# A change to a kernel

A Trainium2 kernel in raw Bass. Each change is traced through the code before it is run; then its result is given, and at the end why.

## The inputs

The reference program's inputs, by name, type and shape:

~~~text
x: float32 [4, 512, 512]
ctx_2048: float32 [4, 1601, 512]
L0_xattn_Wq: float32 [512, 512]
L0_xattn_bq: float32 [512]
L0_xattn_Wkv: float32 [512, 1024]
L0_xattn_bkv: float32 [1024]
L0_xattn_Wp: float32 [512, 512]
L0_xattn_bp: float32 [512]
L0_ffn_ln_w: float32 [512]
L0_ffn_ln_b: float32 [512]
L0_ffn_W1: float32 [2048, 512]
L0_ffn_b1: float32 [2048]
L0_ffn_W2: float32 [512, 2048]
L0_ffn_b2: float32 [512]
~~~

## The kernel

This version passes the check below. Parts that the changes do not touch are left out, as marked.

~~~python
import math
from contextlib import ExitStack
import concourse.bass as bass
from concourse import mybir
F32 = mybir.dt.float32
BF16 = mybir.dt.bfloat16
FP16 = mybir.dt.float16
I32 = mybir.dt.int32
I16 = mybir.dt.int16
I8 = mybir.dt.int8
U16 = mybir.dt.uint16
U8 = mybir.dt.uint8
ALU = mybir.AluOpType
ACT = mybir.ActivationFunctionType
AX = mybir.AxisListType
ds = bass.ds
P = 128
BANK = 512
ROUND = 1.5 * 2.0 ** 23
EPS = 1e-5
TINY_SCALE = 1e-8
MX = 32
BIAS_ROWS = 96
MX_FLOOR = 2.0 ** -119
class Steps:
    def __init__(self, eng, sem, base=0):
        self.eng, self.sem, self.value = eng, sem, base
    def then_wait(self, ins):
        ins.then_inc(self.sem, 1)
        self.value = self.value + 1
        self.eng.wait_ge(self.sem, self.value)
class Phase:
# ... lines 33 to 39 left out
    def sb(self, name, shape, dt=F32):
        return self.stack.enter_context(self.nc.sbuf_tensor(f"{self.name}_{name}", shape, dt))
    def ps(self, name, shape, dt=F32):
        return self.stack.enter_context(self.nc.psum_tensor(f"{self.name}_{name}", shape, dt))
    def sem(self, name):
        return self.stack.enter_context(self.nc.semaphore(f"{self.name}_{name}"))
    def block(self):
        return self.stack.enter_context(self.nc.Block())
def over(ap, n):
    return ap.unsqueeze(2).to_broadcast([ap.shape[0], ap.shape[1], n])
def make_identities(nc, ident, identf):
    with Phase(nc, "ident") as ph:
# ... lines 52 to 54 left out
        def _(pool):
            for m in (ident, identf):
                nc.gpsimd.memset(m[:], 0.0).then_inc(cleared, 1)
            pool.wait_ge(cleared, 2)
            for m in (ident, identf):
# ... lines 60 to 62 left out
WORDS = 13
def prepare(nc, A, ident, identf, arena, scales, v_scale, q_dram, k_dram, v_dram, weights):
    K, T, C, F, H, HD = A.K, A.T, A.C, A.F, A.H, A.HD
    CC, FC = C // P, F // P
    KT, QT = -(-K // P), T // P
    FULL, REST = K // P, K % P
    PAIRS = FULL // 2
    assert KT == FULL + 1 and FULL % 2 == 0
    BYTE_TILES = 2 * WORDS
# ... lines 72 to 80 stand in the diff
        return t // 2 + t % 2 * WORDS if t < BYTE_TILES else t
# ... lines 82 to 88 stand in the diff
    mid, lo, b_parts = (late_places(BIAS_FIRST + (F + C) + i * (F + C) // 2, (F + C) // 2, BF16)[0:BIAS_ROWS]
                        for i in range(3))
    assert BIAS_FIRST + (F + C) * 5 // 2 <= W_FIRST
    w = [late_places(W_FIRST + i * PIECE, PIECE) for i in range(2)]
    wq8 = late_places(W_FIRST + 2 * PIECE, PIECE // 4, I8)
    wi = late_places(W_FIRST + 2 * PIECE + PIECE // 4, PIECE // 2, BF16)
    assert W_FIRST + 2 * PIECE + PIECE * 3 // 4 <= KT * C
    with Phase(nc, "p") as ph:
        wkv = ph.sb("wkv", [P, CC, 2 * C])
# ... lines 98 to 105 stand in the diff
        k8 = ph.sb("k8", [P, C], I8)
        kq = ph.sb("kq", [P, C])
        rest1 = ph.sb("rest1", [P, C])
        vabs = ph.sb("vabs", [P, C])
# ... lines 110 to 122 stand in the diff
        v8 = ctx_words[:, 0:HEAD // 2].bitcast(I8).rearrange("p (u t d) -> p u t d", u=2, d=HD)
# ... lines 124 to 136 stand in the diff
        steps_sem, set_up = ph.sem("vector_steps"), ph.sem("set_up")
        cT_ready, cT_copied = ph.sem("cT_ready"), ph.sem("cT_copied")
        k_ready, k_taken, v_ready, v_taken = (ph.sem(n) for n in ("k_ready", "k_taken", "v_ready", "v_taken"))
        kq_ready, hi_ready, rest_ready, mid_ready, lo_ready = (
            ph.sem(n) for n in ("kq_ready", "hi_ready", "rest_ready", "mid_ready", "lo_ready"))
        vabs_ready, vmax_done = ph.sem("vabs_ready"), ph.sem("vmax_done")
        kT_ready, kT_copied = ph.sem("kT_ready"), ph.sem("kT_copied")
# ... lines 144 to 152 stand in the diff
        v_stored = [ph.sem("even_v_stored"), ph.sem("odd_v_stored")]
        block = ph.block()
        def after_first(eng, sem, value):
            if value > 0:
                eng.wait_ge(sem, value)
        def rows(t):
            return REST if t == FULL else P
        def heads(ap):
            return ap.rearrange("p (h d) -> p h d", d=HD)
        def of_head(h):
            return v32[:, :, h * HD:(h + 1) * HD]
        def inverse_of(h, tiles):
            return inv_v[:, h * HD:(h + 1) * HD].unsqueeze(1).to_broadcast([P, tiles, HD])
        def piece_at(t, delay):
# ... lines 167 to 173 stand in the diff
                b = g % 3
                if g < PAIRS:
                    sp.dma_start(ctx[:, b], A.ctx[2 * g * P:2 * (g + 1) * P, :].rearrange(
                        "(i p) c -> p i c", p=P)).then_inc(c_loaded[b], 16)
                else:
                    sp.dma_start(ctx[0:REST, b, 0, :], A.ctx[FULL * P:K, :]).then_inc(c_loaded[b], 16)
            def load_piece(n):
                if n >= 2:
                    sp.wait_ge(w_bytes, n - 1)
                if n < PIECES // 2:
                    rows_of = A.w1[n * (PIECE // C) * P:(n + 1) * (PIECE // C) * P, :]
                    sp.dma_start(w[n % 2].rearrange("p (i c) -> p i c", c=C),
                                 rows_of.rearrange("(i p) c -> p i c", p=P)).then_inc(w_loaded[n % 2], 16)
                else:
                    i = n - PIECES // 2
                    sp.dma_start(w[n % 2], A.w2[i * P:(i + 1) * P, :]).then_inc(w_loaded[n % 2], 16)
            def store_piece(n):
                sp.wait_ge(w_copied, 2 * n + 2)
# ... lines 192 to 218 stand in the diff
                    store_keys(g - 1)
                if g >= 2 and g % 2 == 0 and g // 2 + 1 < PIECES:
# ... lines 221 to 238 stand in the diff
        def _(pool):
            def differences(t):
                r = rows(t)
                pool.wait_ge(hi_ready, t + 1)
                after_first(pool, mid_ready, t)
                after_first(pool, lo_ready, t)
                nc.gpsimd.tensor_tensor(rest1[0:r, :], kq[0:r, :], parts[0:r, 0, :], ALU.subtract).then_inc(rest_ready, 1)
                pool.wait_ge(mid_ready, t + 1)
                pool.wait_ge(rest_ready, t + 1)
                nc.gpsimd.tensor_tensor(parts[0:r, 2, :], rest1[0:r, :], parts[0:r, 1, :],
                                        ALU.subtract).then_inc(lo_ready, 1)
            for t in range(KT):
                differences(t)
            pool.wait_ge(vmax_done, KT + 1)
            nc.gpsimd.partition_all_reduce(v_scale[:], v_scale[:], P, bass.bass_isa.ReduceOp.max).then_inc(reduced, 1)
            pool.wait_ge(inv_ready, 1)
            for h in range(1, H, 2):
                for part in range(V_PARTS):
                    some = of_head(h)[:, part * KT // V_PARTS:(part + 1) * KT // V_PARTS, :]
# ... lines 258 to 285 stand in the diff
                last.then_inc(kT_ready, 1)
            def turn_weights(n, half):
                pe.wait_ge(wi_ready, n + 1)
                after_first(pe, w_copied, 2 * n + half)
                for i in range(8):
                    q = 8 * half + i
# ... lines 292 to 359 stand in the diff
                    place_of = stage[:, g % 2].rearrange("p n (k e) -> p n k e", e=2)[:, :, :, t % 2]
                else:
                    place_of = stage[:, g % 2, :, t % 2 * P:t % 2 * P + r]
                nc.scalar.activation(place_of[:, 0:8], ps_t[:, 0, :, 0:r], ACT.Copy)
                nc.scalar.activation(place_of[:, 8:12], ps_t[:, 1, 0:4, 0:r], ACT.Copy).then_inc(kT_copied, 1)
# ... lines 365 to 402 stand in the diff
                else:
                    act.wait_ge(v_scaled, V_PARTS * (h // 2 + 1))
                    after_first(act, v16_ready, h - 1)
                    nc.scalar.activation(v8[:, 1], of_head(h), ACT.Copy).then_inc(v_bytes, 1)
                    act.wait_ge(v_bytes, h // 2 + 1)
                after_first(act, v_stored[h % 2], 16 * (h // 2))
                nc.scalar.activation(v16[:, h % 2], v8[:, h % 2], ACT.Copy).then_inc(v16_ready, 1)
# ... lines 410 to 443 stand in the diff
                                                               ALU.mult, ALU.max))
                steps.then_wait(nc.vector.reciprocal(inv[0:r, :], kscale[0:r, :]))
                steps.then_wait(nc.vector.tensor_tensor(heads(k8[0:r, :]), heads(kf[0:r, :]),
                                                        over(inv[0:r, :], HD), ALU.mult))
                after_first(dve, rest_ready, t)
                nc.vector.tensor_tensor(heads(kq[0:r, :]), heads(k8[0:r, :]), over(kscale[0:r, :], HD),
                                        ALU.mult).then_inc(kq_ready, 1)
                dve.wait_ge(kq_ready, t + 1)
            def take_values(t):
                r = rows(t)
                if t == BIAS_TILE:
                    dve.wait_ge(b_stored, 16)
                if t == W_TILE:
                    dve.wait_ge(w_turned, 2 * PIECES)
                if t == FULL:
                    steps.then_wait(nc.vector.memset(v32[:, FULL, :], 0.0))
                dve.wait_ge(v_ready, t + 1)
                nc.vector.tensor_tensor(v32[0:r, place(t), :], ps_v[0:r, t % 2, :], bkv[0:r, C:2 * C],
                                        ALU.add).then_inc(v_taken, 1)
            def largest_value(t):
                r = rows(t)
                dve.wait_ge(vabs_ready, t + 1)
                dve.wait_ge(vmax_done, t + 1)
                nc.vector.tensor_tensor(v_scale[0:r, :], v_scale[0:r, :], vabs[0:r, :], ALU.max).then_inc(vmax_done, 1)
            blocks = lambda ap: ap.rearrange("p (b k) -> p b k", k=MX)
            def powers(n):
                dve.wait_ge(w_loaded[n % 2], n // 2 * 16 + 16)
                steps.then_wait(nc.vector.tensor_reduce(power[:], blocks(w[n % 2]), AX.X, ALU.max,
                                                        apply_absolute_value=True))
# ... lines 473 to 477 left out
            def weight_bytes(n):
                nc.vector.scalar_tensor_tensor(blocks(wq8), blocks(w[n % 2]), 32.0, over(inverse[:], MX),
                                               ALU.mult, ALU.mult).then_inc(w_bytes, 1)
            def weight_values(n):
                dve.wait_ge(w_bytes, n + 1)
                after_first(dve, w_turned, 2 * n)
                nc.vector.scalar_tensor_tensor(blocks(wi), blocks(wq8), 1.0 / 64.0, over(power[:], MX),
                                               ALU.mult, ALU.mult).then_inc(wi_ready, 1)
                dve.wait_ge(wi_ready, n + 1)
            def moments(t):
                if t % HALF_Q == 0:
                    dve.wait_ge(x_loaded[t // HALF_Q], 16)
                steps.then_wait(nc.vector.bn_stats(stats[:], x_tile(t)))
                steps.then_wait(nc.vector.bn_aggr(mv[:, t // HALF_Q, t % HALF_Q, :], stats[:]))
            def variances(i):
                nc.vector.tensor_scalar(var_eps[:, i, :], mv[:, i, :, 1], EPS, None, ALU.add).then_inc(var_ready, 1)
                dve.wait_ge(var_ready, i + 1)
            def deviations(i):
                a, r, v = rec[:, i, :], root[:, i, :], var_eps[:, i, :]
                dve.wait_ge(root_ready, i + 1)
                steps.then_wait(nc.vector.reciprocal(a, r))
                steps.then_wait(nc.vector.tensor_tensor(a, a, v, ALU.mult))
                steps.then_wait(nc.vector.tensor_tensor(a, a, r, ALU.add))
                steps.then_wait(nc.vector.tensor_scalar(a, a, 0.5, None, ALU.mult))
                steps.then_wait(nc.vector.reciprocal(rstd[:, i, :], a))
            def normalise(t):
                i, s = t // HALF_Q, t % HALF_Q
                nc.vector.tensor_scalar(x_tile(t), x_tile(t), mv[:, i, s, 0:1], rstd[:, i, s:s + 1],
                                        ALU.subtract, ALU.mult).then_inc(xn_ready, 1)
            nc.vector.memset(v_scale[:], 0.0).then_inc(vmax_done, 1)
            nc.vector.memset(floor[:], MX_FLOOR).then_inc(set_up, 1)
            nc.vector.memset(exponent[:], 0x7F800000).then_inc(set_up, 1)
            nc.vector.memset(b_parts, 0.0).then_inc(set_up, 1)
# ... lines 511 to 519 stand in the diff
                if piece_at(t, 1) is not None:
                    powers(piece_at(t, 1))
                if piece_at(t, 2) is not None:
# ... lines 523 to 577 stand in the diff
    ROWS = H * QT
    KT = -(-K // P)
    KP = KT * P
    FULL, REST = K // P, K % P
    PAIRS = ROWS // 2
# ... lines 583 to 590 left out
    V_PARTS = {1: (0, 13), 2: (13, 26), 3: (26, 39), 4: (39, KT)}
# ... lines 592 to 607 left out
    with Phase(nc, "a") as ph:
# ... lines 609 to 617 left out
        bias = ph.sb("bias", [P, 2])
# ... lines 619 to 633 left out
        def after_first(eng, sem, value):
            if not isinstance(value, int) or value > 0:
                eng.wait_ge(sem, value)
# ... lines 637 to 651 left out
        def _(pe):
            def scores(row, c, b, slot, q):
                after_first(pe, scores_taken, row * NCH + (c - 1))
                for n0 in range(0, size[c], BANK):
                    w = min(BANK, size[c] - n0)
                    last = nc.tensor.matmul(ps_s[:, b, n0:n0 + w], q,
# ... lines 658 to 660 left out
            def values(row, u, v_slot, part):
                lo, hi = V_PARTS[part]
# ... lines 663 to 667 left out
                for j in range(lo, hi):
                    last = nc.tensor.matmul(ps_o[:, u, 0:HD], nT[:, u, j, :], v_head[:, v_slot, j, :],
# ... lines 670 to 714 left out
        def _(act):
# ... lines 716 to 734 left out
            def exponent(row, u):
                act.wait_ge(bias_ready, row + 1)
                for half, out in enumerate((n8[:, u, :], n16[:, u, 0:K - HALF])):
                    after_first(act, turned[u][half], (row - u) * 8)
                    nc.scalar.activation(out, s_row[:, u, keys_of_half[half]], ACT.Exp, scale=row_scale[:, u, 0:1],
                                         bias=bias[:, u:u + 1],
# ... lines 741 to 800 left out
def finish(nc, A, identf, ident, arena, attn, zinv, v_scale, wp, vectors, wp_loaded, weights, out):
    T, C, F, H, HD = A.T, A.C, A.F, A.H, A.HD
    NT, CC, FC = T // P, C // P, F // P
# ... lines 804 to 816 left out
    parts = view((F + C) // 2, BF16)[0:BIAS_ROWS]
# ... lines 818 to 822 left out
    with Phase(nc, "f") as ph:
# ... lines 824 to 829 left out
        eps, half = ph.sb("eps", [P, 4]), ph.sb("half", [P, 4])
# ... lines 831 to 850 left out
        x_loaded = [ph.sem(f"x{i}_loaded") for i in range(4)]
        w1_loaded, w2_loaded, parts_loaded = ph.sem("w1_loaded"), ph.sem("w2_loaded"), ph.sem("parts_loaded")
        set_up, column_turned, column_ready, wp_scaled = (
            ph.sem(n) for n in ("set_up", "column_turned", "column_ready", "wp_scaled"))
# ... lines 855 to 865 left out
        def after_first(eng, sem, value):
            if value > 0:
                eng.wait_ge(sem, value)
# ... lines 869 to 925 left out
        def _(pe):
            def turn_heads(k):
# ... lines 928 to 931 left out
                for j in range(CC):
                    last = nc.tensor.transpose(ps_a[:, j, :], scaled[:, k % 2, j * P:(j + 1) * P], identf[:])
                last.then_inc(aT_ready, 1)
            def project(k):
                if k is None:
                    return
                pe.wait_ge(aT_copied, k + 1)
                after_first(pe, x1_ready, k)
                for j in range(CC):
                    last = nc.tensor.matmul(ps_p[:], aT[:, k % 2, j, :], wp[:, j, :],
                                            start=(j == 0), stop=(j == CC - 1))
                last.then_inc(p_ready, 1)
            def turn_hidden(k):
# ... lines 945 to 948 left out
                for j in range(CC):
                    last = nc.tensor.transpose(ps_h[:, j, :], hq[:, k % 2, j * P:(j + 1) * P], ident[:])
                last.then_inc(hT_ready, 1)
            def up(t):
# ... lines 953 to 955 left out
                for n in range(NB):
# ... lines 957 to 959 left out
                    for j in range(CC):
                        last = nc.tensor.matmul(ps_u[:, n % 2, :], hT[:, t % 2, j, :],
                                                w1[:, j, n * BANK:(n + 1) * BANK], start=False, stop=(j == CC - 1))
                    last.then_inc(up_ready, 1)
            def down(t):
# ... lines 965 to 967 left out
                for i in range(2):
                    after_first(pe, gT_copied, 2 * t + i - 1)
                    for j in range(8 * i, 8 * i + 8):
                        last = nc.tensor.transpose(ps_g[:, i, j - 8 * i, :], gq[:, t % 2, j * P:(j + 1) * P], ident[:])
# ... lines 972 to 974 left out
                for i in range(2):
                    pe.wait_ge(gT_copied, 2 * t + i + 1)
                    for j in range(8 * i, 8 * i + 8):
                        last = nc.tensor.matmul(ps_y[:], gT[:, t % 2, j, :], w2[:, j, :],
# ... lines 979 to 1057 left out
            def roots(i):
                act.wait_ge(var_ready, i + 1)
                nc.scalar.activation(root[:, i % 2, :], var_eps[:, i % 2, :], ACT.Sqrt).then_inc(root_ready, 1)
# ... lines 1061 to 1170 left out
def build(nc, A, out):
    T, K, C, F, H = A.T, A.K, A.C, A.F, A.H
    NT = T // P
    NK = -(-K // P)
    q_dram = nc.dram_tensor("q_transposed", (C, T), BF16, kind="Internal").ap()
# ... lines 1176 to 1180 left out
    with ExitStack() as stack:
        def sb(name, shape, dt=F32):
            return stack.enter_context(nc.sbuf_tensor(name, shape, dt))
        ident, identf = sb("ident", [P, P], BF16), sb("identf", [P, P])
        make_identities(nc, ident, identf)
        scales = sb("scales", [P, NT, H, 2])
        v_scale = sb("v_scale", [P, C])
        arena = sb("arena", [P, NK * C])
        prepare(nc, A, ident, identf, arena[:], scales, v_scale, q_dram, k_dram, v_dram, (w1_dram, w2_dram, bias_dram))
        with ExitStack() as attn_scope:
            attn = attn_scope.enter_context(nc.sbuf_tensor("attn", [P, NT, C], F32))
            zinv = attn_scope.enter_context(nc.sbuf_tensor("zinv", [P, H * NT], F32))
            wp = attn_scope.enter_context(nc.sbuf_tensor("wp", [P, C // P, C], F32))
# ... lines 1194 to 1203 left out
        self.ctx = t["ctx_2048"].rearrange("b t c -> (b t) c")
        self.wq, self.bq = t["L0_xattn_Wq"], t["L0_xattn_bq"]
        self.wkv, self.bkv = t["L0_xattn_Wkv"], t["L0_xattn_bkv"]
# ... lines 1207 to 1209 left out
        self.T, self.C = self.x.shape
        self.K = self.ctx.shape[0]
        self.F = self.w1.shape[0]
        self.H = 16
        self.HD = self.C // self.H
# ... lines 1215 to 1231 left out
~~~

## The check

Each version is built for the chip and then run in the instruction-level simulator with its race detector on. The run must end, and the outputs must be finite and agree with the reference within bounds. A version can fail by a data race, a semaphore race, a deadlock, NaN or inf, wrong values, a read of memory that it has not written, or a refusal by the build. The simulator fills memory that was never written with NaN and refuses most reads of bytes that still belong to an earlier tile.

## Change 1, to the kernel above

~~~diff
--- before.py
+++ after.py
@@ -72,9 +72,18 @@
     PIECE = 2048
     PIECES = 2 * F * C // P // PIECE
     B = PIECE // MX
-    X_TILE = 32
     V_PARTS = 3
     HALF_Q = QT // 2
+    FIRST_QUERY, SECOND_X = 22, 38
+    STATISTICS, PER_TILE = [10, 40], [1, 2]
+    ITEMS = []
+    for tile in range(KT):
+        ITEMS.append(("k", tile))
+        if FIRST_QUERY <= tile < FIRST_QUERY + QT and (tile - FIRST_QUERY) % 2 == 0:
+            ITEMS.append(("q", (tile - FIRST_QUERY) // 2))
+    ITEMS += [("q", t) for t in range(HALF_Q, QT)]
+    N = len(ITEMS)
+    item_of = {item: i for i, item in enumerate(ITEMS)}
     w1_dram, w2_dram, bias_dram = weights
     v32 = arena.rearrange("p (t c) -> p t c", c=C)
     def place(t):
@@ -82,7 +91,7 @@
     def late_places(first, words, dt=F32):
         v = arena[:, first:first + words]
         return v if dt == F32 else v.bitcast(dt)
-    BIAS_FIRST, BIAS_TILE = BYTE_TILES * C, BYTE_TILES
+    BIAS_FIRST, BIAS_TILE, BIAS_STEP = BYTE_TILES * C, BYTE_TILES, 4
     W_TILE = 39
     W_FIRST = W_TILE * C
     bias = late_places(BIAS_FIRST, F + C)[0:BIAS_ROWS]
@@ -98,8 +107,7 @@
         bkv = ph.sb("bkv", [P, 2 * C])
         wq = ph.sb("wq", [P, CC, C])
         bq = ph.sb("bq", [P, C])
-        x_first = ph.sb("x_first", [P, HALF_Q, C])
-        x_second = wkv[:].rearrange("p j n -> p (j n)").rearrange("p (t c) -> p t c", c=C)
+        x = ph.sb("x", [P, HALF_Q, C])
         ctx = ph.sb("ctx", [P, 3, 2, C])
         ctxT = ph.sb("ctxT", [P, 2, CC, P])
         kf = ph.sb("kf", [P, C])
@@ -110,13 +118,14 @@
         parts = ph.sb("parts", [P, 3, C], BF16)
         stage = ph.sb("stage", [P, 2, 3 * CC, 2 * P], BF16)
         amax, kscale, inv = (ph.sb(n, [P, H]) for n in ("amax", "kscale", "inv"))
-        wT = ph.sb("wT", [P, 2, PIECE], BF16)
+        wT = ph.sb("wT", [P, PIECE], BF16)
         power, inverse, floor = (ph.sb(n, [P, B]) for n in ("power", "inverse", "floor"))
         exponent = ph.sb("exponent", [P, B], I32)
         stats = ph.sb("stats", [P, 6])
         mv = ph.sb("mv", [P, 2, HALF_Q, 2])
         var_eps, root, rec, rstd = (ph.sb(n, [P, 2, HALF_Q]) for n in ("var_eps", "root", "rec", "rstd"))
         qiT = ph.sb("qiT", [P, 2, CC, P], BF16)
+        qi = ph.sb("qi", [P, 2, C], BF16)
         inv_v = ph.sb("inv_v", [P, C])
         ctx_words = ctx[:].rearrange("p b i c -> p (b i c)")
         HEAD = KT * HD
@@ -124,13 +133,14 @@
         v16 = ctx_words[:, HEAD // 2:HEAD // 2 + HEAD].bitcast(FP16).rearrange("p (u t d) -> p u t d", u=2, d=HD)
         tiny, per_127, minus, root_hd = (ph.sb(n, [P, H]) for n in ("tiny", "per_127", "minus", "root_hd"))
         magic = ph.sb("magic", [P, 1])
-        qf, qi = kf, parts[:, 0, :]
+        qf = kf
         ps_c = ph.ps("ps_c", [P, CC, P])
         ps_k = ph.ps("ps_k", [P, 2, C])
         ps_v = ph.ps("ps_v", [P, 2, C])
         ps_t = ph.ps("ps_t", [P, 2, 8, P], BF16)
         ps_w = ph.ps("ps_w", [P, 8, P], BF16)
-        wkv_loaded, wq_loaded, bias_loaded = ph.sem("wkv_loaded"), ph.sem("wq_loaded"), ph.sem("bias_loaded")
+        wk_loaded, wv_loaded, wq_loaded, bkv_loaded, bias_loaded = (
+            ph.sem(n) for n in ("wk_loaded", "wv_loaded", "wq_loaded", "bkv_loaded", "bias_loaded"))
         c_loaded = [ph.sem(f"ctx{i}_loaded") for i in range(3)]
         w_loaded = [ph.sem("even_w_loaded"), ph.sem("odd_w_loaded")]
         x_loaded = [ph.sem("first_x_loaded"), ph.sem("second_x_loaded")]
@@ -144,9 +154,9 @@
         k_stored = [ph.sem("even_k_stored"), ph.sem("odd_k_stored")]
         b_ready, b_stored = ph.sem("bias_ready"), ph.sem("bias_stored")
         w_bytes, wi_ready, w_turned, w_copied = (ph.sem(n) for n in ("w_bytes", "wi_ready", "w_turned", "w_copied"))
-        w_stored = [ph.sem("even_w_stored"), ph.sem("odd_w_stored")]
+        w_stored = ph.sem("w_stored")
         var_ready, root_ready, xn_ready = ph.sem("var_ready"), ph.sem("root_ready"), ph.sem("xn_ready")
-        qi_ready, qiT_ready, qiT_copied = ph.sem("qi_ready"), ph.sem("qiT_ready"), ph.sem("qiT_copied")
+        qi_ready, qiT_copied = ph.sem("qi_ready"), ph.sem("qiT_copied")
         q_stored = [ph.sem("even_q_stored"), ph.sem("odd_q_stored")]
         reduced, inv_ready = ph.sem("reduced"), ph.sem("inv_ready")
         v8_ready, v_scaled, v_bytes, v16_ready = (ph.sem(n) for n in ("v8_ready", "v_scaled", "v_bytes", "v16_ready"))
@@ -167,7 +177,7 @@
             n = (t - delay) // 4
             return n if (t - delay) % 4 == 0 and 0 <= n < PIECES else None
         def x_tile(t):
-            return x_first[:, t, :] if t < HALF_Q else x_second[:, t - HALF_Q, :]
+            return x[:, t % HALF_Q, :]
         @block.sync
         def _(sp):
             def load_ctx(g):
@@ -192,27 +202,39 @@
                 if n < PIECES // 2:
                     out = w1_dram.rearrange("p (j i k) -> p j i k", j=CC, k=P)[:, :, 4 * n:4 * n + 4, :]
                     sp.dma_start(out.rearrange("p j i k -> p j (i k)"),
-                                 wT[:, n % 2, :].rearrange("p (j o) -> p j o", j=CC)).then_inc(w_stored[n % 2], 16)
+                                 wT[:].rearrange("p (j o) -> p j o", j=CC)).then_inc(w_stored, 16)
                 else:
                     i = n - PIECES // 2
                     sp.dma_start(w2_dram.rearrange("p (j c) -> p j c", c=C)[:, :, i * P:(i + 1) * P],
-                                 wT[:, n % 2, :].rearrange("p (j k) -> p j k", k=P)).then_inc(w_stored[n % 2], 16)
+                                 wT[:].rearrange("p (j k) -> p j k", k=P)).then_inc(w_stored, 16)
             def store_keys(g):
-                sp.wait_ge(kT_copied, min(2 * g + 2, KT))
+                sp.wait_ge(kT_copied, item_of["k", min(2 * g + 1, FULL)] + 1)
                 w_ = 2 * P if g < PAIRS else REST
                 sp.dma_start(k_cols[:, :, 2 * g * P:2 * g * P + w_], stage[:, g % 2, :, 0:w_]).then_inc(k_stored[g % 2], 16)
             k_cols = k_dram.rearrange("s (j p) n -> p (s j) n", p=P)
+            def load_x(half):
+                sp.dma_start(x[:], A.x[half * HALF_Q * P:(half + 1) * HALF_Q * P, :].rearrange(
+                    "(t p) c -> p t c", p=P)).then_inc(x_loaded[half], 16)
+            def store_query(t):
+                sp.wait_ge(qiT_copied, t + 1)
+                sp.dma_start(q_dram.rearrange("(j p) t -> p j t", p=P)[:, :, t * P:(t + 1) * P],
+                             qiT[:, t % 2]).then_inc(q_stored[t % 2], 16)
             load_ctx(0)
-            sp.dma_start(bkv[:], A.bkv.partition_broadcast(P)).then_inc(wkv_loaded, 16)
             load_ctx(1)
-            load_ctx(2)
-            load_piece(0)
-            load_piece(1)
             for g in range(PAIRS):
-                sp.wait_ge(cT_ready, 2 * g + 2)
+                sp.wait_ge(cT_ready, item_of["k", 2 * g + 1] + 1)
+                if g == 0:
+                    load_ctx(2)
+                    load_piece(0)
                 if g + 3 <= PAIRS:
                     load_ctx(g + 3)
-                if g == 0:
+                if g == 1:
+                    load_piece(1)
+                    sp.dma_start(wq[:], A.wq.rearrange("(j p) n -> p j n", p=P)).then_inc(wq_loaded, 16)
+                    sp.dma_start(bq[:], A.bq.partition_broadcast(P)).then_inc(wq_loaded, 16)
+                if g == 2:
+                    load_x(0)
+                if g == BIAS_STEP // 2 + 4:
                     sp.wait_ge(b_ready, 1)
                     sp.dma_start(bias_dram, b_parts).then_inc(b_stored, 16)
                 if g >= 1:
@@ -221,18 +243,19 @@
                     load_piece(g // 2 + 1)
                 if g >= 3 and (g - 3) % 2 == 0 and (g - 3) // 2 < PIECES:
                     store_piece((g - 3) // 2)
-            sp.wait_ge(v_ready, KT)
-            sp.dma_start(x_second, A.x[HALF_Q * P:T, :].rearrange("(t p) c -> p t c", p=P)).then_inc(x_loaded[1], 16)
+                if 0 <= 2 * g - FIRST_QUERY - 4 < QT:
+                    store_query((2 * g - FIRST_QUERY - 4) // 2)
+                if 2 * g == SECOND_X:
+                    sp.wait_ge(cT_ready, item_of["q", HALF_Q - 1] + 1)
+                    load_x(1)
             store_keys(PAIRS - 1)
             store_keys(PAIRS)
-            for t in range(QT):
-                sp.wait_ge(qiT_copied, t + 1)
-                sp.dma_start(q_dram.rearrange("(j p) t -> p j t", p=P)[:, :, t * P:(t + 1) * P],
-                             qiT[:, t % 2]).then_inc(q_stored[t % 2], 16)
+            for t in range(HALF_Q, QT):
+                store_query(t)
             for i in range(2):
                 sp.wait_ge(q_stored[i], 16 * (QT // 2))
-                sp.wait_ge(w_stored[i], 16 * (PIECES // 2))
                 sp.wait_ge(v_stored[i], 16 * (H // 2))
+            sp.wait_ge(w_stored, 16 * PIECES)
             sp.wait_ge(k_stored[0], 16 * ((PAIRS + 2) // 2))
             sp.wait_ge(k_stored[1], 16 * ((PAIRS + 1) // 2))
         @block.gpsimd
@@ -258,28 +281,49 @@
                     nc.gpsimd.tensor_tensor(some, some, inverse_of(h, KT // V_PARTS), ALU.mult).then_inc(v_scaled, 1)
         @block.tensor
         def _(pe):
-            def turn_ctx(t):
+            def turn_in(i):
+                kind, t = ITEMS[i]
+                r = rows(t) if kind == "k" else P
+                after_first(pe, cT_copied, i)
+                if kind == "k":
+                    if t % 2 == 0:
+                        pe.wait_ge(c_loaded[t // 2 % 3], t // 6 * 16 + 16)
+                    source = ctx[0:r, t // 2 % 3, t % 2, :]
+                else:
+                    pe.wait_ge(xn_ready, t + 1)
+                    source = x_tile(t)
+                for j in range(CC):
+                    last = nc.tensor.transpose(ps_c[:, j, 0:r], source[:, j * P:(j + 1) * P], identf[0:r, 0:r])
+                last.then_inc(cT_ready, 1)
+            def product(out, i, r, weights):
+                for j in range(CC):
+                    last = nc.tensor.matmul(out, ctxT[:, i % 2, j, 0:r], weights[:, j],
+                                            start=(j == 0), stop=(j == CC - 1))
+                return last
+            def project(i):
+                kind, t = ITEMS[i]
+                pe.wait_ge(cT_copied, i + 1)
+                after_first(pe, k_taken, i - 1)
+                if kind == "q":
+                    product(ps_k[:, i % 2, :], i, P, wq[:]).then_inc(k_ready, 1)
+                    return
                 r = rows(t)
-                if t % 2 == 0:
-                    pe.wait_ge(c_loaded[t // 2 % 3], t // 6 * 16 + 16)
-                after_first(pe, cT_copied, t)
-                for j in range(CC):
-                    last = nc.tensor.transpose(ps_c[:, j, 0:r], ctx[0:r, t // 2 % 3, t % 2, j * P:(j + 1) * P],
-                                               identf[0:r, 0:r])
-                last.then_inc(cT_ready, 1)
-            def project(t):
-                r = rows(t)
-                pe.wait_ge(cT_copied, t + 1)
-                for ps, ready, taken, col in ((ps_k, k_ready, k_taken, 0), (ps_v, v_ready, v_taken, C)):
-                    after_first(pe, taken, t - 1)
+                product(ps_k[0:r, i % 2, :], i, r, wkv[:, :, 0:C]).then_inc(k_ready, 1)
+                if t == 0:
+                    pe.wait_ge(wv_loaded, 16)
+                after_first(pe, v_taken, t - 1)
+                product(ps_v[0:r, t % 2, :], i, r, wkv[:, :, C:2 * C]).then_inc(v_ready, 1)
+            def turn_out(i):
+                kind, t = ITEMS[i]
+                after_first(pe, kT_copied, i)
+                if kind == "q":
+                    pe.wait_ge(qi_ready, t + 1)
                     for j in range(CC):
-                        last = nc.tensor.matmul(ps[0:r, t % 2, :], ctxT[:, t % 2, j, 0:r],
-                                                wkv[:, j, col:col + C], start=(j == 0), stop=(j == CC - 1))
-                    last.then_inc(ready, 1)
-            def turn_parts(t):
+                        last = nc.tensor.transpose(ps_t[:, 0, j, :], qi[:, t % 2, j * P:(j + 1) * P], ident[:])
+                    last.then_inc(kT_ready, 1)
+                    return
                 r = rows(t)
                 pe.wait_ge(lo_ready, t + 1)
-                after_first(pe, kT_copied, t)
                 for n in range(3 * CC):
                     last = nc.tensor.transpose(ps_t[:, n // 8, n % 8, 0:r],
                                                parts[0:r, n // CC, (n % CC) * P:(n % CC + 1) * P], ident[0:r, 0:r])
@@ -292,68 +336,49 @@
                     src = q % 4 * C + q // 4 * P if n < PIECES // 2 else q * P
                     last = nc.tensor.transpose(ps_w[:, i, :], wi[:, src:src + P], ident[:])
                 last.then_inc(w_turned, 1)
-            pe.wait_ge(wkv_loaded, 32)
-            turn_ctx(0)
-            for t in range(KT):
-                if t + 1 < KT:
-                    turn_ctx(t + 1)
-                project(t)
-                if t >= 1:
-                    turn_parts(t - 1)
+            turn_in(0)
+            pe.wait_ge(wk_loaded, 16)
+            for i in range(N):
+                kind, t = ITEMS[i]
+                if i + 1 < N:
+                    turn_in(i + 1)
+                if (kind, t) == ("q", 0):
+                    pe.wait_ge(wq_loaded, 32)
+                project(i)
+                if i >= 1:
+                    turn_out(i - 1)
                 for half in range(2):
-                    if piece_at(t, 4 + half) is not None:
+                    if kind == "k" and piece_at(t, 4 + half) is not None:
                         turn_weights(piece_at(t, 4 + half), half)
-            def turn_x(t):
-                pe.wait_ge(xn_ready, t + 1)
-                pe.wait_ge(cT_copied, KT + t)
-                for j in range(CC):
-                    last = nc.tensor.transpose(ps_c[:, j, :], x_tile(t)[:, j * P:(j + 1) * P], identf[:])
-                last.then_inc(cT_ready, 1)
-            def project_query(t):
-                n = KT + t
-                pe.wait_ge(cT_copied, n + 1)
-                pe.wait_ge(k_taken, n - 1)
-                for j in range(CC):
-                    last = nc.tensor.matmul(ps_k[:, n % 2, :], ctxT[:, n % 2, j, :], wq[:, j, :],
-                                            start=(j == 0), stop=(j == CC - 1))
-                last.then_inc(k_ready, 1)
-            def turn_query(t):
-                pe.wait_ge(qi_ready, t + 1)
-                after_first(pe, qiT_copied, t - 1)
-                for j in range(CC):
-                    last = nc.tensor.transpose(ps_t[:, t % 2, j, :], qi[:, j * P:(j + 1) * P], ident[:])
-                last.then_inc(qiT_ready, 1)
-            pe.wait_ge(wq_loaded, 32)
-            turn_x(0)
-            turn_parts(KT - 1)
-            project_query(0)
-            turn_x(1)
-            project_query(1)
-            pe.wait_ge(kT_copied, KT)
-            for t in range(QT):
-                if t + 2 < QT:
-                    turn_x(t + 2)
-                    project_query(t + 2)
-                turn_query(t)
+            turn_out(N - 1)
         @block.scalar
         def _(act):
-            def copy_c(n):
-                r = rows(n) if n < KT else P
-                act.wait_ge(cT_ready, n + 1)
-                nc.scalar.activation(ctxT[:, n % 2, :, 0:r], ps_c[:, :, 0:r], ACT.Copy).then_inc(cT_copied, 1)
+            def copy_in(i):
+                kind, t = ITEMS[i]
+                r = rows(t) if kind == "k" else P
+                act.wait_ge(cT_ready, i + 1)
+                nc.scalar.activation(ctxT[:, i % 2, :, 0:r], ps_c[:, :, 0:r], ACT.Copy).then_inc(cT_copied, 1)
             def parts_of(t):
                 r = rows(t)
                 act.wait_ge(kq_ready, t + 1)
-                after_first(act, kT_ready, t)
+                if t:
+                    act.wait_ge(kT_ready, item_of["k", t - 1] + 1)
                 nc.scalar.activation(parts[0:r, 0, :], kq[0:r, :], ACT.Copy).then_inc(hi_ready, 1)
                 act.wait_ge(v_taken, t + 1)
                 act.wait_ge(vmax_done, t + 1)
                 nc.scalar.activation(vabs[0:r, :], v32[0:r, place(t), :], ACT.Abs).then_inc(vabs_ready, 1)
                 act.wait_ge(rest_ready, t + 1)
                 nc.scalar.activation(parts[0:r, 1, :], rest1[0:r, :], ACT.Copy).then_inc(mid_ready, 1)
-            def copy_parts(t):
+            def copy_out(i):
+                kind, t = ITEMS[i]
+                act.wait_ge(kT_ready, i + 1)
+                if kind == "q":
+                    after_first(act, q_stored[t % 2], 16 * (t // 2))
+                    nc.scalar.activation(qiT[:, t % 2], ps_t[:, 0, 0:CC, :], ACT.Copy).then_inc(qiT_copied, 1)
+                    act.wait_ge(qiT_copied, t + 1)
+                    act.sem_inc(kT_copied, 1)
+                    return
                 r, g = rows(t), t // 2
-                act.wait_ge(kT_ready, t + 1)
                 if t % 2 == 0:
                     after_first(act, k_stored[g % 2], 16 * (g // 2))
                 if t < BYTE_TILES:
@@ -365,38 +390,20 @@
             def copy_weights(n, half):
                 act.wait_ge(w_turned, 2 * n + half + 1)
                 if half == 0:
-                    after_first(act, w_stored[n % 2], 16 * (n // 2))
-                nc.scalar.activation(wT[:, n % 2, half * 8 * P:(half + 1) * 8 * P].rearrange("p (i k) -> p i k", k=P),
+                    after_first(act, w_stored, 16 * n)
+                nc.scalar.activation(wT[:, half * 8 * P:(half + 1) * 8 * P].rearrange("p (i k) -> p i k", k=P),
                                      ps_w[:], ACT.Copy).then_inc(w_copied, 1)
             def roots(i):
                 act.wait_ge(var_ready, i + 1)
                 nc.scalar.activation(root[:, i, :], var_eps[:, i, :], ACT.Sqrt).then_inc(root_ready, 1)
-            act.dma_start(wkv[:], A.wkv.rearrange("(j p) n -> p j n", p=P)).then_inc(wkv_loaded, 16)
+            wkv_rows = A.wkv.rearrange("(j p) n -> p j n", p=P)
+            act.dma_start(wkv[:, :, 0:C], wkv_rows[:, :, 0:C]).then_inc(wk_loaded, 16)
+            act.dma_start(bkv[:], A.bkv.partition_broadcast(P)).then_inc(bkv_loaded, 16)
+            act.dma_start(wkv[:, :, C:2 * C], wkv_rows[:, :, C:2 * C]).then_inc(wv_loaded, 16)
+            copy_in(0)
+            copy_in(1)
             act.dma_start(bias[:, 0:F], A.b1.partition_broadcast(BIAS_ROWS)).then_inc(bias_loaded, 16)
             act.dma_start(bias[:, F:F + C], A.b2.partition_broadcast(BIAS_ROWS)).then_inc(bias_loaded, 16)
-            act.dma_start(wq[:], A.wq.rearrange("(j p) n -> p j n", p=P)).then_inc(wq_loaded, 16)
-            act.dma_start(bq[:], A.bq.partition_broadcast(P)).then_inc(wq_loaded, 16)
-            act.dma_start(x_first[:], A.x[0:HALF_Q * P, :].rearrange("(t p) c -> p t c", p=P)).then_inc(x_loaded[0], 16)
-            copy_c(0)
-            copy_c(1)
-            for t in range(KT):
-                parts_of(t)
-                if t + 2 < KT:
-                    copy_c(t + 2)
-                if t >= 1:
-                    copy_parts(t - 1)
-                for half in range(2):
-                    if piece_at(t, 4 + half) is not None:
-                        copy_weights(piece_at(t, 4 + half), half)
-                if t == X_TILE + HALF_Q:
-                    roots(0)
-            copy_c(KT)
-            copy_parts(KT - 1)
-            copy_c(KT + 1)
-            def copy_query(t):
-                act.wait_ge(qiT_ready, t + 1)
-                after_first(act, q_stored[t % 2], 16 * (t // 2))
-                nc.scalar.activation(qiT[:, t % 2], ps_t[:, t % 2, 0:CC, :], ACT.Copy).then_inc(qiT_copied, 1)
             def round_values(h):
                 if h % 2 == 0:
                     act.wait_ge(v8_ready, h // 2 + 1)
@@ -410,34 +417,50 @@
             def store_values(h):
                 act.wait_ge(v16_ready, h + 1)
                 act.dma_start(v_dram[h], v16[:, h % 2].rearrange("p t d -> p (t d)")).then_inc(v_stored[h % 2], 16)
-            for t in range(QT):
-                if t == 2:
-                    roots(1)
-                if t + 2 < QT:
-                    copy_c(KT + t + 2)
-                copy_query(t)
-                if t >= 1:
-                    store_values(t - 1)
-                round_values(t)
-            store_values(QT - 1)
+            for i in range(N):
+                kind, t = ITEMS[i]
+                if kind == "k":
+                    parts_of(t)
+                if i + 2 < N:
+                    copy_in(i + 2)
+                if i >= 1:
+                    copy_out(i - 1)
+                if kind == "k":
+                    for half in range(2):
+                        if piece_at(t, 4 + half) is not None:
+                            copy_weights(piece_at(t, 4 + half), half)
+                    for half in range(2):
+                        if t == STATISTICS[half] + HALF_Q // PER_TILE[half]:
+                            roots(half)
+                else:
+                    for h in range(2 * (t - HALF_Q) - 1, 2 * (t - HALF_Q) + 1):
+                        if h >= 0:
+                            round_values(h)
+                            store_values(h)
+            copy_out(N - 1)
+            round_values(H - 1)
+            store_values(H - 1)
         @block.vector
         def _(dve):
             steps = Steps(dve, steps_sem)
-            def split_bias():
-                dve.wait_ge(bias_loaded, 32)
-                dve.wait_ge(set_up, 8)
-                steps.then_wait(nc.vector.tensor_copy(mid, bias))
-                nc.vector.tensor_copy(b_parts[0:1, :], mid[0:1, :])
-                steps.then_wait(nc.vector.tensor_tensor(bias, bias, mid, ALU.subtract))
-                steps.then_wait(nc.vector.tensor_copy(mid, bias))
-                nc.vector.tensor_copy(b_parts[32:33, :], mid[32:33, :])
-                steps.then_wait(nc.vector.tensor_tensor(lo, bias, mid, ALU.subtract))
-                nc.vector.tensor_copy(b_parts[64:65, :], lo[64:65, :]).then_inc(b_ready, 1)
+            def split_bias(step):
+                if step == 0:
+                    dve.wait_ge(bias_loaded, 32)
+                    steps.then_wait(nc.vector.tensor_copy(mid, bias))
+                if step == 1:
+                    nc.vector.tensor_copy(b_parts[0:1, :], mid[0:1, :])
+                    steps.then_wait(nc.vector.tensor_tensor(bias, bias, mid, ALU.subtract))
+                if step == 2:
+                    steps.then_wait(nc.vector.tensor_copy(mid, bias))
+                    nc.vector.tensor_copy(b_parts[32:33, :], mid[32:33, :])
+                if step == 3:
+                    steps.then_wait(nc.vector.tensor_tensor(lo, bias, mid, ALU.subtract))
+                    nc.vector.tensor_copy(b_parts[64:65, :], lo[64:65, :]).then_inc(b_ready, 1)
             def split(t):
-                r = rows(t)
-                dve.wait_ge(k_ready, t + 1)
-                nc.vector.tensor_tensor(kf[0:r, :], ps_k[0:r, t % 2, :], bkv[0:r, 0:C], ALU.add).then_inc(k_taken, 1)
-                dve.wait_ge(k_taken, t + 1)
+                r, i = rows(t), item_of["k", t]
+                dve.wait_ge(k_ready, i + 1)
+                nc.vector.tensor_tensor(kf[0:r, :], ps_k[0:r, i % 2, :], bkv[0:r, 0:C], ALU.add).then_inc(k_taken, 1)
+                dve.wait_ge(k_taken, i + 1)
                 steps.then_wait(nc.vector.tensor_reduce(amax[0:r, :], heads(kf[0:r, :]), AX.X, ALU.max,
                                                         apply_absolute_value=True))
                 steps.then_wait(nc.vector.scalar_tensor_tensor(kscale[0:r, :], amax[0:r, :], 1.0 / 127.0, tiny[0:r, :],
@@ -511,9 +534,46 @@
             for constant, value in ((tiny, TINY_SCALE), (per_127, 1.0 / 127.0), (minus, -1.0), (root_hd, HD ** -0.5),
                                     (magic, ROUND)):
                 nc.vector.memset(constant[:], value).then_inc(set_up, 1)
-            dve.wait_ge(wkv_loaded, 32)
-            split_bias()
-            for t in range(KT):
+            def query(t):
+                i = item_of["q", t]
+                qh = heads(qf[:])
+                if t == 0:
+                    dve.wait_ge(wq_loaded, 32)
+                dve.wait_ge(k_ready, i + 1)
+                nc.vector.tensor_tensor(qf[:], ps_k[:, i % 2, :], bq[:], ALU.add).then_inc(k_taken, 1)
+                dve.wait_ge(k_taken, i + 1)
+                steps.then_wait(nc.vector.tensor_reduce(amax[:], qh, AX.X, ALU.max, apply_absolute_value=True))
+                steps.then_wait(nc.vector.scalar_tensor_tensor(amax[:], amax[:], HD ** -0.5, per_127[:],
+                                                               ALU.mult, ALU.mult))
+                nc.vector.scalar_tensor_tensor(scales[:, t, :, 1], amax[:], TINY_SCALE, minus[:], ALU.max, ALU.mult)
+                nc.vector.tensor_tensor(scales[:, t, :, 0], amax[:], tiny[:], ALU.max)
+                steps.then_wait(nc.vector.tensor_tensor(inv[:], amax[:], tiny[:], ALU.max))
+                steps.then_wait(nc.vector.reciprocal(inv[:], inv[:]))
+                steps.then_wait(nc.vector.tensor_tensor(inv[:], inv[:], root_hd[:], ALU.mult))
+                steps.then_wait(nc.vector.tensor_tensor(qh, qh, over(inv[:], HD), ALU.mult))
+                if t >= 2:
+                    dve.wait_ge(kT_ready, item_of["q", t - 2] + 1)
+                nc.vector.scalar_tensor_tensor(qi[:, t % 2, :], qf[:], ROUND, magic[:].to_broadcast([P, C]),
+                                               ALU.add, ALU.subtract).then_inc(qi_ready, 1)
+                dve.wait_ge(qi_ready, t + 1)
+            def value_bytes(h):
+                after_first(dve, v16_ready, h - 1)
+                nc.vector.tensor_tensor(v8[:, 0], of_head(h), inverse_of(h, KT), ALU.mult).then_inc(v8_ready, 1)
+            def scale_of_values():
+                dve.wait_ge(reduced, 1)
+                steps.then_wait(nc.vector.tensor_scalar(v_scale[:], v_scale[:], 1.0 / 127.0, TINY_SCALE, ALU.mult, ALU.max))
+                nc.vector.reciprocal(inv_v[:], v_scale[:]).then_inc(inv_ready, 1)
+                dve.wait_ge(inv_ready, 1)
+            dve.wait_ge(set_up, 8)
+            dve.wait_ge(bkv_loaded, 16)
+            for kind, t in ITEMS:
+                if kind == "q":
+                    if t == HALF_Q:
+                        scale_of_values()
+                    query(t)
+                    if t >= HALF_Q:
+                        value_bytes(2 * (t - HALF_Q))
+                    continue
                 split(t)
                 take_values(t)
                 largest_value(t)
@@ -523,55 +583,20 @@
                     weight_bytes(piece_at(t, 2))
                 if piece_at(t, 3) is not None:
                     weight_values(piece_at(t, 3))
-                if 0 <= t - X_TILE < HALF_Q:
-                    moments(t - X_TILE)
-                if t == X_TILE + HALF_Q:
-                    variances(0)
-                if t == X_TILE + HALF_Q + 1:
-                    deviations(0)
-                if 0 <= t - (X_TILE + HALF_Q + 1) < HALF_Q:
-                    normalise(t - (X_TILE + HALF_Q + 1))
-            def query(t):
-                n = KT + t
-                qh = heads(qf[:])
-                dve.wait_ge(k_ready, n + 1)
-                nc.vector.tensor_tensor(qf[:], ps_k[:, n % 2, :], bq[:], ALU.add).then_inc(k_taken, 1)
-                dve.wait_ge(k_taken, n + 1)
-                steps.then_wait(nc.vector.tensor_reduce(amax[:], qh, AX.X, ALU.max, apply_absolute_value=True))
-                steps.then_wait(nc.vector.scalar_tensor_tensor(amax[:], amax[:], HD ** -0.5, per_127[:],
-                                                               ALU.mult, ALU.mult))
-                nc.vector.scalar_tensor_tensor(scales[:, t, :, 1], amax[:], TINY_SCALE, minus[:], ALU.max, ALU.mult)
-                nc.vector.tensor_tensor(scales[:, t, :, 0], amax[:], tiny[:], ALU.max)
-                steps.then_wait(nc.vector.tensor_tensor(inv[:], amax[:], tiny[:], ALU.max))
-                steps.then_wait(nc.vector.reciprocal(inv[:], inv[:]))
-                steps.then_wait(nc.vector.tensor_tensor(inv[:], inv[:], root_hd[:], ALU.mult))
-                steps.then_wait(nc.vector.tensor_tensor(qh, qh, over(inv[:], HD), ALU.mult))
-                after_first(dve, qiT_ready, t)
-                nc.vector.scalar_tensor_tensor(qi, qf[:], ROUND, magic[:].to_broadcast([P, C]),
-                                               ALU.add, ALU.subtract).then_inc(qi_ready, 1)
-                dve.wait_ge(qi_ready, t + 1)
-            def value_bytes(h):
-                after_first(dve, v16_ready, h - 1)
-                nc.vector.tensor_tensor(v8[:, 0], of_head(h), inverse_of(h, KT), ALU.mult).then_inc(v8_ready, 1)
-            dve.wait_ge(reduced, 1)
-            steps.then_wait(nc.vector.tensor_scalar(v_scale[:], v_scale[:], 1.0 / 127.0, TINY_SCALE, ALU.mult, ALU.max))
-            nc.vector.reciprocal(inv_v[:], v_scale[:]).then_inc(inv_ready, 1)
-            dve.wait_ge(inv_ready, 1)
-            dve.wait_ge(kT_ready, KT)
-            for t in range(QT):
-                if 1 <= t <= 2:
-                    for s in range(HALF_Q // 2):
-                        moments(HALF_Q + (t - 1) * (HALF_Q // 2) + s)
-                if t == 2:
-                    variances(1)
-                query(t)
-                if t == 2:
-                    deviations(1)
-                if 2 <= t < 2 + HALF_Q // 2:
-                    for s in range(2):
-                        normalise(HALF_Q + 2 * (t - 2) + s)
-                if t % 2 == 0:
-                    value_bytes(t)
+                if 0 <= t - BIAS_STEP < 8 and (t - BIAS_STEP) % 2 == 0:
+                    split_bias((t - BIAS_STEP) // 2)
+                for half, per_tile in enumerate(PER_TILE):
+                    step, last = t - STATISTICS[half], HALF_Q // per_tile
+                    if 0 <= step < last:
+                        for n in range(per_tile):
+                            moments(half * HALF_Q + per_tile * step + n)
+                    if step == last:
+                        variances(half)
+                    if step == last + 1:
+                        deviations(half)
+                    if last + 1 <= step < 2 * last + 1:
+                        for n in range(per_tile):
+                            normalise(half * HALF_Q + per_tile * (step - last - 1) + n)
 def attention(nc, A, arena, q_dram, k_dram, v_dram, scales, attn, zinv, wp, vectors, wp_loaded):
     T, K, C, H, HD = A.T, A.K, A.C, A.H, A.HD
     QT = T // P
~~~

### Trace

1. Diff in order.
- Constants: `X_TILE` goes; `ITEMS`, `item_of`, `N`, `STATISTICS`, `PER_TILE`, `BIAS_STEP` come in.
- Buffers: one `x` replaces `x_first`/`x_second`; `wT` loses a slot; `qi` gets its own two slots.
- Semaphores: `wk_loaded`, `wv_loaded`, `bkv_loaded` and a single `w_stored` appear; `qiT_ready` goes.
- SP: loads delayed, query stores interleaved, `load_x(1)` at `SECOND_X`.
- PE: `turn_in`, `project`, `turn_out` over items, through `ps_c`, `ps_k`, `ps_v`, `ps_t`.
- ACT: `copy_in`, `copy_out` with `act.sem_inc(kT_copied, 1)`, split `wkv` DMA, values rounded within late queries.
- DVE: `split_bias` in four steps, `query` indexed by item, statistics spread over tiles.

2. Numbers. Two banks for `ps_k [P, 2, C]` suggest C=512, so CC=4, and H=16 gives HD=32. The old `store_values(QT - 1)` over all heads gives QT=16. KT odd, divisible by 3, and the assertion 39·512+5632=25600 ≤ KT·512, fit KT=51, PAIRS=25. With F=2048, PIECES=8. Queries 0..7 follow k22, k24, ..., k36; queries 8..15 follow k50; N=67. k50 is item 58, q8 is item 59.

3. Space. `wT` shrinks by 4096 bytes per partition, `qi` adds 2048, `x` equals the old `x_first`. PSUM tiles are unchanged at 1+2+2+2+1=8 banks. No growth.

4. Initial loads. Is each operand written before its first read? PE waits `wk_loaded` 16 before project(0) and `wv_loaded` 16 before the first value product; DVE waits `bkv_loaded` 16; `wq_loaded` counts two DMAs and both PE and DVE wait 32. `dve.wait_ge(set_up, 8)` covers floor, exponent, b_parts and five constants, 8 in all. Closed.

5. `ps_c` and `ctxT`. turn_in(i) waits `cT_copied` i, so item i-1 has left `ps_c`. copy_in(i) writes `ctxT[:, i % 2]`, last read by project(i-2). It waits `cT_ready` i+1, and turn_in(i) is issued in trip i-1 after project(i-2). The Trainium skill states that matmuls start and complete in program order, so that count implies the read is over. This holds for query trips, which have no `parts_of`.

6. `ps_k` and `ps_v`. project(i) waits `k_taken` i-1, so item i-2, the slot's previous user, is taken. Both `split` and `query` add one per item in `ITEMS` order and index by `i % 2`. `ps_v` keeps `t % 2` with `v_taken` t-1. For k23 after q0, the value slot's previous user is k21 and the threshold is 22. It fits.

7. `ps_t`. turn_out(i) waits `kT_copied` i. A key raises it once on its second activation. A query raises `qiT_copied` on the activation, waits for it, then `sem_inc`. Could the sequencer increment overtake the read? The skill's warning is that a sequencer instruction follows dispatch only; here `act.wait_ge(qiT_copied, t + 1)` stands between, and that increment is attached to the activation. Could two increments swap? ScalarE's queue is strict FIFO, the earlier key copy precedes the query copy, and the next activation is issued after the `sem_inc`. Counts stay one per item in order.

8. `parts`, `qi`, `kf`. parts_of(23) waits `kT_ready` item(k22)+1, which is turn_out(k22), issued in q0's trip before k23. Query results no longer share `parts`. `qi[:, t % 2]` is rewritten after `kT_ready` item(q t-2)+1. `qf = kf` is used by DVE alone, and both paths wait for the last reader (`qi_ready`, or the step after `k8`).

9. `x`. load_x(0) issues at g=2. Moments 0..7 run at tiles 10..17, variances and `roots(0)` at 18, deviations at 19, normalise 0..7 at 19..26. q0 is turned in around k22 and needs `xn_ready` 1; q7 after k36 needs 8, reached at 26. At g=19 SP waits `cT_ready` item(q7)+1, so every read of the first half is finished. Second half: moments 8..15 at tiles 40..43 after `x_loaded[1]`, variances 44, deviations 45, normalise pairs at 45..48. `xn_ready` is 16 before q8. Could roots(1) stall ACT in a cycle? It comes after that trip's parts and copies, and DVE at tile 44 already has `vabs_ready` from `parts_of(44)`. No cycle.

10. Single `wT`. copy_weights(n, 0) at tile 4n+4 waits `w_stored` 16n. store_piece(n-1) is at g=2n+1, after `cT_ready` of k(4n+3) and `w_copied` 2n. For n=6, tile 28 waits 96; store 5 is at g=13 after k27. Only one store is in flight, so the shared DMA count is exact. Loads of pieces 2..7 sit at g=2,4,...,12 and wait w_bytes n-1; at g=12, `w_bytes` 6 comes from tile 22.

11. Bias. Steps at tiles 4, 6, 8, 10; `b_ready` at 10; SP waits at g=6, past k13. take_values(26) waits `b_stored`. `mid` is overwritten only at tile 8, after the waited step of tile 6 on the same queue. W_TILE 39 waits `w_turned` 16, reached at tile 33. Nothing crosses.

12. Key and query stores. store_keys(g-1) in trip g needs copy_out(k 2g-1), done in ACT trip k 2g. store_query(t) runs at g=t+13. copy_out(q2), in ACT's k27 trip, needs `q_stored[0]` 16, issued at g=13 after `cT_ready` of k27; PE issues that turn in q2's trip, needing only copy_in(q2), already done. store_keys(25) uses k50. Queries 8..15 follow afterwards, and q15 waits for q13's store, independent of q15.

13. Late queries. Pool needs `vmax_done` 52 = 1+51, reached at k50; DVE takes `scale_of_values` before q8. ACT trip 59 copies in 61, copies out 58, rounds head 0 (`v8_ready` 1 from q8). Trip 60 rounds heads 1 and 2: `v8_ready` 2 comes from value_bytes(2) at q9, which needs `v16_ready` 1 and project(60), whose input was copied in trip 58. q10's value_bytes(4) needs 3, met in trip 60. q15 gives heads 13, 14; head 15 closes. Final waits: 128 for each v and q semaphore, `w_stored` 128. `v8`/`v16` overlay `ctx` and are first written after q8's `k_ready`, behind all context transposes.

14. The riskiest new access is `turn_out` rewriting `ps_t` after a query copy, closed by `act.wait_ge(qiT_copied, t + 1)` before the `sem_inc`; next is the reload of `x`, closed by the `cT_ready` wait for q7. No fault was found in the printed lines; residual risk is the checker's view of `kT_copied` raised in two ways. The forecast is a pass.

Verdict before the run: it passes the check (chance of passing: 85 in 100).

### Result

The version passed the check. It also gave the right result on a Trainium2 chip.

## Why change 1 passed

A near version failed with a semaphore race:

~~~text
SemaphoreRace: PE (I-648) waits for semaphore $102 p_wk_loaded >= 16, which can be met by Activation (I-2644) (incremented it to 16) and also by Activation (I-2645) (incremented it to 32): on hardware the wait may pass after either.
~~~

From that version to this one:

~~~diff
--- before.py
+++ after.py
@@ -140,6 +140,6 @@
         ps_t = ph.ps("ps_t", [P, 2, 8, P], BF16)
         ps_w = ph.ps("ps_w", [P, 8, P], BF16)
-        wk_loaded, wv_loaded, wq_loaded, bias_loaded = (
-            ph.sem(n) for n in ("wk_loaded", "wv_loaded", "wq_loaded", "bias_loaded"))
+        wk_loaded, wv_loaded, wq_loaded, bkv_loaded, bias_loaded = (
+            ph.sem(n) for n in ("wk_loaded", "wv_loaded", "wq_loaded", "bkv_loaded", "bias_loaded"))
         c_loaded = [ph.sem(f"ctx{i}_loaded") for i in range(3)]
         w_loaded = [ph.sem("even_w_loaded"), ph.sem("odd_w_loaded")]
@@ -399,5 +399,5 @@
             wkv_rows = A.wkv.rearrange("(j p) n -> p j n", p=P)
             act.dma_start(wkv[:, :, 0:C], wkv_rows[:, :, 0:C]).then_inc(wk_loaded, 16)
-            act.dma_start(bkv[:], A.bkv.partition_broadcast(P)).then_inc(wk_loaded, 16)
+            act.dma_start(bkv[:], A.bkv.partition_broadcast(P)).then_inc(bkv_loaded, 16)
             act.dma_start(wkv[:, :, C:2 * C], wkv_rows[:, :, C:2 * C]).then_inc(wv_loaded, 16)
             copy_in(0)
@@ -566,5 +566,5 @@
                 dve.wait_ge(inv_ready, 1)
             dve.wait_ge(set_up, 8)
-            dve.wait_ge(wk_loaded, 32)
+            dve.wait_ge(bkv_loaded, 16)
             for kind, t in ITEMS:
                 if kind == "q":
~~~

The rule comes from the message and is backed by the Trainium skill's DMA page: a wait must not be reachable by an increment that it does not count and that is ordered neither after the wait nor after the increments it counts, and less than the full count on a semaphore shared by two DMAs in flight says nothing about which one landed.

The start-up loads are where this could most easily break. PE waits `wk_loaded >= 16` before the first key product, while ACT has issued the key half of `wkv`, then `bkv`, then the value half back to back. In the passing version each has its own semaphore: `wk_loaded`, `bkv_loaded`, `wv_loaded`. DVE waits `bkv_loaded` 16, and since the `bkv` load no longer raises `wk_loaded`, 16 on `wk_loaded` can only mean the key weights.

The near version put both the key-weight load and the `bkv` load on `wk_loaded`. The message names two Activation instructions raising that semaphore to 16 and 32. From the differing lines they are likely the `wkv[:, :, 0:C]` and `bkv` DMAs. DVE's wait for 32 was a full count, but PE's wait for 16 was not: it could pass on `bkv`, or on a mix of both DMAs' increments, before `wkv` had landed.

`wq_loaded` and `bias_loaded` also count two DMAs, but every printed wait on them asks for 32.

The trace in hindsight. The forecast was right. Step 4 decided it: it listed `wk_loaded` 16, `wv_loaded` 16, `bkv_loaded` 16 and the full 32 on `wq_loaded`. It did not say why the separate names matter, and step 14 ranked the `ps_t` rewrite as riskiest, whereas the run of the near version shows the load semaphores to be the tender place. The recounts hold: 67 items, k50 at 58, q8 at 59, 8 `set_up` increments, `w_stored` 128. Step 2 takes C=512 and KT=51 partly as a guess from shapes and assertions. The pass settles step 14's doubt about `kT_copied` being raised both by an activation and by `act.sem_inc`.

To carry over. When a change splits or moves start-up loads, check for each semaphore that every wait asks for the full count of all DMAs on it that are ordered neither after the wait nor after the completion of the DMAs that the wait counts; a wait for 16 is sound only if one DMA alone can bring it there.
